# A change to a kernel

A Trainium2 kernel in Tile for eight cores. Each change is traced through the code before it is run; then its result is given, and at the end why.

## The inputs

From the reference program:

~~~python
kernel_name = 'mk_flamingo_gated_d1_seqx_r4_252ca5'
~~~

The reference program's inputs, by name, type and shape, before any split over the cores:

~~~text
x: bfloat16 [16, 100, 512]
ctx_2048: bfloat16 [16, 361, 512]
g_xattn: bfloat16 [1]
g_ffn: bfloat16 [1]
L0_xattn_Wq: bfloat16 [512, 512]
L0_xattn_Wk: bfloat16 [512, 512]
L0_xattn_Wv: bfloat16 [512, 512]
L0_ffn_router_w: bfloat16 [8, 512]
L0_ffn_w_gate_up: bfloat16 [8, 512, 2048]
L0_ffn_w_down: bfloat16 [8, 1024, 512]
L0_ffn_shared_gate_up: bfloat16 [512, 2048]
L0_ffn_shared_down: bfloat16 [1024, 512]
~~~

## The kernel

This version passes the check below.

~~~python
from concourse import bass, mybir
from concourse.masks import make_identity
BF = mybir.dt.bfloat16
F32 = mybir.dt.float32
I32 = mybir.dt.int32
AF = mybir.ActivationFunctionType
OP = mybir.AluOpType
AX = mybir.AxisListType.X
RG = [list(range(8))]
CORES = ("core_a", "core_b", "hbm")
NB = 2
N = 100
M = 361
D = 512
H = 32
E = 8
CAP = 48
S = E * CAP
MT = [(0, 121), (121, 120), (241, 120)]
ACT_EXP_LN_SET = "natural_log_exp_and_others"
SAFE_NORM2 = 240.0
def input_shard_spec():
    return {"x": (CORES, None, None), "ctx_2048": (CORES, None, None)}
def kernel(tc, ins, outs):
    nc = tc.nc
    out = outs[0]
    pid = nc.partition_id()
    with (
        tc.sbuf_pool(name="cst", bufs=1) as cst,
        tc.sbuf_pool(name="wk", bufs=2) as wk,
        tc.sbuf_pool(name="fb", bufs=1) as fb,
        tc.psum_pool(name="ps", bufs=1) as ps,
    ):
        _kernel(tc, nc, ins, out, pid, cst, wk, fb, ps)
def _kernel(tc, nc, ins, out, pid, cst, wk, fb, ps):
    V, A, G, T = nc.vector, nc.scalar, nc.gpsimd, nc.tensor
    ET = mybir.EngineType
    Wk, Wv = ins["L0_xattn_Wk"], ins["L0_xattn_Wv"]
    wk_n = cst.tile([128, 4, D], BF, name="wk_n", tag="wkn")
    wv_n = cst.tile([128, 4, D], BF, name="wv_n")
    wq_n = cst.tile([128, 4, D], BF, name="wq_n", tag="wqn")
    x_n = cst.tile([N, NB, D], BF, name="x_n")
    c_n = cst.tile([128, 6, D], BF, name="c_n", tag="early")
    r_n = cst.tile([E, D], BF, name="r_n")
    gx = cst.tile([128, 2], BF, name="gx")
    ctx = ins["ctx_2048"].rearrange("b m d -> (b m) d")
    def halves(w, s):
        return w.rearrange("(c p s) i -> s p c i", p=128, s=2)[s]
    nc.sync.dma_start(out=x_n[:], in_=ins["x"].rearrange("b n d -> n b d"))
    nc.sync.dma_start(out=wq_n[:], in_=ins["L0_xattn_Wq"].rearrange("(c p) i -> p c i", p=128))
    nc.sync.dma_start(out=wk_n[:, 0:2], in_=halves(Wk, 0))
    nc.sync.dma_start(out=wk_n[:, 2:4], in_=halves(Wv, 0))
    nc.sync.dma_start(out=c_n[:, 0:3], in_=ctx[0:384].rearrange("(t p) d -> p t d", p=128))
    nc.sync.dma_start(out=wv_n[:, 0:2], in_=halves(Wk, 1))
    nc.sync.dma_start(out=wv_n[:, 2:4], in_=halves(Wv, 1))
    nc.sync.dma_start(out=c_n[:, 3:5], in_=ctx[384:640].rearrange("(t p) d -> p t d", p=128))
    nc.sync.dma_start(out=c_n[:82, 5], in_=ctx[640:722])
    nc.sync.dma_start(out=r_n[:], in_=ins["L0_ffn_router_w"][:, :])
    nc.sync.dma_start(out=gx[:, 0:1], in_=ins["g_xattn"][:].unsqueeze(0).to_broadcast([128, 1]))
    nc.sync.dma_start(out=gx[:, 1:2], in_=ins["g_ffn"][:].unsqueeze(0).to_broadcast([128, 1]))
    sgu = cst.tile([128, 4, 2048], BF, name="sgu", tag="sgu")
    sdn = cst.tile([128, 8, D], BF, name="sdn")
    egu = cst.tile([128, 4, 2048], BF, name="egu")
    edn = cst.tile([128, 8, D], BF, name="edn")
    nc.sync.dma_start(out=sgu[:], in_=ins["L0_ffn_shared_gate_up"].rearrange("(a p) f -> p a f", p=128))
    nc.sync.dma_start(out=sdn[:], in_=ins["L0_ffn_shared_down"].rearrange("(a p) f -> p a f", p=128))
    nc.sync.dma_start(out=egu[:], in_=ins["L0_ffn_w_gate_up"][bass.ds(pid, 1)].rearrange("o (a p) f -> p (o a) f", p=128))
    nc.sync.dma_start(out=edn[:], in_=ins["L0_ffn_w_down"][bass.ds(pid, 1)].rearrange("o (a p) f -> p (o a) f", p=128))
    with tc.manual_schedule(engines={ET.PE, ET.Activation, ET.DVE, ET.Pool}):
        _compute(tc, nc, ins, out, cst, wk, fb, ps, V, A, G, T, wk_n, wv_n, wq_n, x_n, c_n, r_n, gx, sgu, sdn, egu, edn)
def _compute(tc, nc, ins, out, cst, wk, fb, ps, V, A, G, T, wk_n, wv_n, wq_n, x_n, c_n, r_n, gx, sgu, sdn, egu, edn):
    A.preload_act_table_set(ACT_EXP_LN_SET)
    def mtile(shape, dt):
        return ps.tile(shape, dt, name="m", tag="m", bufs=3)
    def stile(shape, dt):
        return ps.tile(shape, dt, name="s", tag="s", bufs=2)
    ones = cst.tile([128, D], BF, name="ones")
    V.memset(ones[:], 1.0)
    ident = cst.tile([128, 128], BF, name="ident")
    make_identity(nc, ident[:])
    eps6 = cst.tile([128, 1], F32, name="eps6")
    eps5 = cst.tile([128, 1], F32, name="eps5")
    V.memset(eps6[:], 1e-6)
    V.memset(eps5[:], 1e-5)
    pidx = cst.tile([128, 1], I32, name="pidx")
    G.iota(pidx[:], pattern=[[0, 1]], base=0, channel_multiplier=1)
    blk = cst.tile([128, 8, 16], BF, name="blk")
    ones8 = ones[:, :128].rearrange("p (a b) -> p a b", a=8)
    G.affine_select(blk[:], ones8, pattern=[[-16, 8], [0, 16]], compare_op=OP.is_ge, fill=0.0, base=0, channel_multiplier=1)
    G.affine_select(blk[:], blk[:], pattern=[[16, 8], [0, 16]], compare_op=OP.is_ge, fill=0.0, base=15, channel_multiplier=-1)
    ones4 = ones[:].rearrange("p (a b) -> p a b", a=4)
    ssel = cst.tile([128, 4, 32], BF, name="ssel")
    G.affine_select(ssel[:], ones4[:, :, :32], pattern=[[128, 4], [-16, 32]], compare_op=OP.is_ge, fill=0.0, base=0, channel_multiplier=1)
    G.affine_select(ssel[:], ssel[:], pattern=[[-128, 4], [16, 32]], compare_op=OP.is_ge, fill=0.0, base=15, channel_multiplier=-1)
    bsel = cst.tile([32, 4, 128], BF, name="bsel")
    G.affine_select(bsel[:], ones4[:32], pattern=[[128, 4], [1, 128]], compare_op=OP.is_ge, fill=0.0, base=0, channel_multiplier=-16)
    G.affine_select(bsel[:], bsel[:], pattern=[[-128, 4], [-1, 128]], compare_op=OP.is_ge, fill=0.0, base=15, channel_multiplier=16)
    va = cst.tile([128, 3, NB, H, 17], BF, name="va")
    for mt in range(3):
        G.memset(va[:, mt, :, :, 16:17], 1.0)
    pball = cst.tile([128, 13, 832], BF, name="pball")
    G.memset(pball[:, :, 800:832], 0.0)
    nk = cst.tile([128, NB, M], BF, name="nk")
    nq = cst.tile([128, NB, 2 * N], BF, name="nq")
    tri = cst.tile([N, N], BF, name="tri")
    G.affine_select(tri[:], ones[:N, :N], pattern=[[1, N]], compare_op=OP.is_gt, fill=0.0, base=0, channel_multiplier=-1)
    iota_c = cst.tile([N, CAP], BF, name="iota_c")
    G.iota(iota_c[:], pattern=[[1, CAP]], base=1, channel_multiplier=0, allow_small_or_imprecise_dtypes=True)
    wdesc = cst.tile([N, E], F32, name="wdesc")
    G.iota(wdesc[:], pattern=[[-1, E]], base=E, channel_multiplier=0, allow_small_or_imprecise_dtypes=True)
    warm = mtile([128, D], F32)
    for _ in range(7):
        T.matmul(warm[:], ones[:, :128], ones[:], start=True, stop=True)
    wkT = cst.tile([128, 4, D], BF, name="wkT")
    wvT = cst.tile([128, 4, D], BF, name="wvT")
    wqT = cst.tile([128, 4, D], BF, name="wqT")
    rwT = cst.tile([128, 4, E], BF, name="rwT")
    cT = cst.tile([128, 4, NB * M], BF, name="cT")
    xT = cst.tile([128, 4, NB, N], BF, name="xT")
    qbd = cst.tile([128, NB, 4, 2, N], BF, name="qbd")
    kT = cst.tile([128, NB, 4, M], BF, name="kT")
    def keep_warm(n):
        for _ in range(n):
            w = mtile([128, D], F32)
            T.matmul(w[:], ones[:, :128], ones[:], start=True, stop=True)
    def transpose_half(dst, src, h, tile, eng):
        p = tile([128, 2, D], BF)
        for k in range(2):
            for c in range(4):
                T.transpose(p[:, k, c * 128:(c + 1) * 128], src[:, c, (2 * h + k) * 128:(2 * h + k + 1) * 128], ident[:])
        if eng is A:
            A.copy(dst[:, 2 * h:2 * h + 2], p[:])
        else:
            V.tensor_copy(dst[:, 2 * h:2 * h + 2], p[:])
    def ln_apply(src, dst, st):
        mv = wk.tile([N, 2], F32, name="ln_mv")
        rs = wk.tile([N, 1], F32, name="ln_rs")
        V.bn_aggr(mv[:], st)
        A.activation(rs[:], mv[:, 1:2], AF.Ln, bias=eps5[:N])
        A.activation(rs[:], rs[:], AF.Exp, scale=-0.5)
        return mv, rs
    def k_proj(w, b, mt):
        m0, sz = MT[mt]
        c0 = b * M + m0
        p = mtile([128, D], F32)
        for k in range(4):
            T.matmul(p[:sz], cT[:, k, c0:c0 + sz], w[:, k, :], start=k == 0, stop=k == 3)
        return p
    def otile1(shape, dt):
        return ps.tile(shape, dt, name="o", tag="o", bufs=1)
    def squares(raw, shape):
        t = wk.tile(shape, BF, name="sq", bufs=4)
        A.activation(t[:], raw, AF.Square)
        return t
    def head_sum(p, sq):
        T.matmul(p, blk[:].rearrange("p h i -> p (h i)"), sq, start=True, stop=True)
    def rms(p, shape):
        ln = wk.tile(shape, F32, name="lnr")
        r = wk.tile(shape, F32, name="rr", bufs=4)
        A.activation(ln[:], p, AF.Ln, bias=eps6[:], scale=1.0 / 16)
        A.activation(r[:], ln[:], AF.Exp, scale=-0.5)
        return r
    def note_sq(acc, ap, shape, first):
        if first:
            G.tensor_mul(acc, ap, ap)
            return
        t = wk.tile(shape, BF, name=f"nsq{len(shape)}")
        G.tensor_mul(t[:], ap, ap)
        G.tensor_add(acc, acc, t[:])
    class KP:
        def __init__(self, b, cp):
            self.b, self.cs = b, (2 * cp, 2 * cp + 1)
        def proj(self, wide=False):
            if wide:
                s = stile([128, 2, 512], F32)
                self.raw = [s[:, 0, :M], s[:, 1, :M]]
            else:
                self.raw = [mtile([128, M], F32)[:] for _ in range(2)]
            for raw, c in zip(self.raw, self.cs):
                for k in range(4):
                    T.matmul(raw, wkT[:, k, c * 128:(c + 1) * 128], cT[:, k, self.b * M:self.b * M + M], start=k == 0, stop=k == 3)
        def square(self):
            self.sq = [squares(raw, [128, M]) for raw in self.raw]
        def ss(self):
            self.r = []
            for i, t in enumerate((otile1, mtile)):
                p = t([128, M], F32)
                head_sum(p[:], self.sq[i][:])
                self.r.append(rms(p[:], [128, M]))
        def mul(self):
            for raw, c, r in zip(self.raw, self.cs, self.r):
                dst = kT[:, self.b, c]
                V.tensor_tensor(dst, raw, r[:], op=OP.mult)
    class K1:
        def __init__(self):
            self.kr = cst.tile([128, 4, M], BF, name="kr1", tag="wqn")
            self.sq = cst.tile([128, 4, M], BF, name="sq1", tag="wkn")
        def proj(self, c):
            p = mtile([128, M], F32)
            for k in range(4):
                T.matmul(p[:], wkT[:, k, c * 128:(c + 1) * 128], cT[:, k, M:2 * M], start=k == 0, stop=k == 3)
            V.tensor_copy(self.kr[:, c], p[:])
            G.tensor_mul(self.sq[:, c], self.kr[:, c], self.kr[:, c])
        def ss(self):
            p = otile1([32, M], F32)
            for c in range(4):
                T.matmul(p[:], ssel[:, c, :], self.sq[:, c], start=c == 0, stop=c == 3)
            ln = wk.tile([32, M], F32, name="lnc")
            self.r = wk.tile([32, M], BF, name="rc1")
            A.activation(ln[:], p[:], AF.Ln, bias=eps6[:32], scale=1.0 / 16)
            A.activation(self.r[:], ln[:], AF.Exp, scale=-0.5)
        def mul(self, c):
            rb = mtile([128, M], F32)
            T.matmul(rb[:], bsel[:, c, :], self.r[:], start=True, stop=True)
            V.tensor_tensor(kT[:, 1, c], self.kr[:, c], rb[:], op=OP.mult)
    def v_evac(p, b, mt, eng):
        sz = MT[mt][1]
        o, i = va[:sz, mt, b, :, 0:16], p[:sz].rearrange("p (h d) -> p h d", d=16)
        if eng is A:
            A.copy(o, i)
        else:
            V.tensor_copy(o, i)
    def note_k(b, cp):
        for c in (2 * cp, 2 * cp + 1):
            note_sq(nk[:, b], kT[:, b, c], [128, M], c == 0)
    def note_q(i):
        for c in (2 * i, 2 * i + 1):
            note_sq(nq[:], qbd[:, :, c].rearrange("p b j n -> p b (j n)"), [128, NB, 2 * N], c == 0)
    def do_flag():
        mx = wk.tile([128, 3], F32, name="bmx")
        for i, (t, cols) in enumerate(((nk[:, 0], M), (nk[:, 1], M), (nq[:].rearrange("p b f -> p (b f)"), 4 * N))):
            p = mtile([128, 4 * N], F32)
            head_sum(p[:, :cols], t)
            V.reduce_max(mx[:, i:i + 1], p[:, :cols], axis=AX)
        indb = wk.tile([128, 3], BF, name="indb")
        V.tensor_scalar(indb[:], mx[:], SAFE_NORM2, None, op0=OP.is_gt)
        return flag_load(indb[:], 128, 3, "safe")
    def flag_load(ind, rows, cols, name):
        p = mtile([128, D], F32)
        T.matmul(p[:1, :cols], ones[:rows, 0:1], ind, start=True, stop=True)
        fl = wk.tile([1, 1], F32, name="fl")
        fli = cst.tile([1, 1], I32, name=f"fli_{name}")
        V.reduce_sum(fl[:], p[:1, :cols], axis=AX)
        V.tensor_copy(fli[:], fl[:])
        return nc.values_load(fli[:], min_val=0, max_val=512)
    x1 = cst.tile([N, NB, D], F32, name="x1")
    st2 = cst.tile([N, NB, 2, 6], F32, name="st2")
    xn2 = cst.tile([N, NB, D], BF, name="xn2")
    xn2T = cst.tile([128, NB, 4, N], BF, name="xn2T")
    tg = cst.tile([128, 2], F32, name="tg")
    units = [(b, cp, gp, mt) for b in range(NB) for cp in range(2) for gp in range(2) for mt in range(3)]
    pb = {}
    otile = {}
    def scores(u):
        b, cp, gp, mt = units[u]
        m0, sz = MT[mt]
        s = stile([128, 2, 512], F32)
        for c2 in range(2):
            for g2 in range(2):
                g = 2 * gp + g2
                c = 2 * cp + c2
                r = slice(32 * g, 32 * g + 32)
                T.matmul(s[:sz, g2, c2 * 200:c2 * 200 + 200], kT[r, b, c, m0:m0 + sz],
                         qbd[r, b, c].rearrange("p j n -> p (j n)"), start=True, stop=True)
        pb[u] = pball[:, u % 13, :]
        A.activation(pb[u][:sz, 0:800].rearrange("p (a f) -> p a f", a=2), s[:sz, :, 0:400], AF.Exp, scale=0.25)
    def av(grp):
        b, cp, gp, _ = units[3 * grp]
        if gp == 0:
            otile[b, cp] = ps.tile([128, 16, 17], F32, name="o", tag="o", bufs=1)
        o = otile[b, cp]
        for c2 in range(2):
            for g2 in range(2):
                for j in range(2):
                    hl = 8 * c2 + 2 * (2 * gp + g2) + j
                    i0 = g2 * 400 + c2 * 200 + j * 100
                    for mt in range(3):
                        sz = MT[mt][1]
                        T.matmul(o[:, hl, :], pb[3 * grp + mt][:sz, i0:i0 + 128], va[:sz, mt, b, 16 * cp + hl, :],
                                 start=mt == 0, stop=mt == 2)
    def o_evac(b, cp):
        o = otile[b, cp]
        cs = slice(cp * 256, cp * 256 + 256)
        rc = wk.tile([N, 16], F32, name="rc")
        at = wk.tile([N, 256], F32, name="at")
        V.reciprocal(rc[:], o[:N, :, 16])
        V.tensor_mul(at[:].rearrange("p (h d) -> p h d", d=16), o[:N, :, 0:16], rc[:].unsqueeze(2).to_broadcast([N, 16, 16]))
        V.scalar_tensor_tensor(x1[:, b, cs], at[:], tg[:N, 0:1], x_n[:, b, cs], op0=OP.mult, op1=OP.add)
        V.bn_stats(st2[:, b, cp], x1[:, b, cs])
    def attention_exact():
        q8 = qbd[:].rearrange("p b c j n -> p (b c) j n")
        k8 = kT[:].rearrange("p b c m -> p (b c) m")
        v8 = va[:].rearrange("p t b (c h) d -> p t (b c) h d", h=8)
        x8 = x_n[:].rearrange("p b (c f) -> p (b c) f", f=128)
        y8 = x1[:].rearrange("p b (c f) -> p (b c) f", f=128)
        with tc.For_i(0, 8, 1) as i:
            sm = fb.tile([N, 8], F32, name="fsm")
            qf = fb.tile([128, 2, N], BF, name="fq")
            kf = fb.tile([128, M], BF, name="fk")
            V.tensor_copy(qf[:], q8[:, bass.ds(i, 1)].rearrange("p o j n -> p (o j) n"))
            V.tensor_copy(kf[:], k8[:, bass.ds(i, 1)].rearrange("p o m -> p (o m)"))
            o = otile1([128, 8, 16], F32)
            for hl in range(8):
                r = slice(32 * (hl // 2), 32 * (hl // 2) + 32)
                p = mtile([128, D], F32)
                T.matmul(p[:N, :M], qf[r, hl % 2, :], kf[r], start=True, stop=True)
                mx = fb.tile([N, 1], F32, name="fmx")
                V.reduce_max(mx[:], p[:N, :M], axis=AX)
                A.mul(mx[:], mx[:], -0.25)
                pe = fb.tile([N, M], BF, name="fpe")
                A.activation(pe[:], p[:N, :M], AF.Exp, scale=0.25, bias=mx[:], accum_out=sm[:, hl:hl + 1])
                pt = mtile([128, 3, 128], BF)
                pts = fb.tile([128, 3, 128], BF, name="fpts")
                for mt in range(3):
                    m0, sz = MT[mt]
                    T.transpose(pt[:sz, mt, :N], pe[:, m0:m0 + sz], ident[:N, :N])
                V.tensor_copy(pts[:120, :, :N], pt[:120, :, :N])
                V.tensor_copy(pts[96:121, 0, :N], pt[96:121, 0, :N])
                for mt in range(3):
                    sz = MT[mt][1]
                    T.matmul(o[:N, hl, :], pts[:sz, mt, :N], v8[:sz, mt, bass.ds(i, 1), hl, 0:16].rearrange("p o d -> p (o d)"),
                             start=mt == 0, stop=mt == 2)
            at = fb.tile([N, 8, 16], F32, name="fat")
            V.reciprocal(sm[:], sm[:])
            V.tensor_mul(at[:], o[:N], sm[:].unsqueeze(2).to_broadcast([N, 8, 16]))
            V.scalar_tensor_tensor(y8[:, bass.ds(i, 1), :].rearrange("p o f -> p (o f)"), at[:].rearrange("p h d -> p (h d)"), tg[:N, 0:1],
                                   x8[:, bass.ds(i, 1), :].rearrange("p o f -> p (o f)"), op0=OP.mult, op1=OP.add)
        for b in range(NB):
            for cp in range(2):
                V.bn_stats(st2[:, b, cp], x1[:, b, cp * 256:cp * 256 + 256])
    mask = cst.tile([N, NB, E], BF, name="mask")
    cm = cst.tile([N, NB, E], BF, name="cm")
    sel = cst.tile([N, NB, E, CAP], BF, name="sel")
    selT = cst.tile([128, 3, NB, N], BF, name="selT")
    xs = cst.tile([N, NB, D], BF, name="xs")
    R = {}
    def router_ln(b):
        R[b, "ln"] = ln_apply(x1[:, b], xn2[:, b], st2[:, b])
    def router_xn(b):
        mv, rs = R[b, "ln"]
        V.tensor_scalar(xn2[:, b], x1[:, b], mv[:, 0:1], rs[:], op0=OP.subtract, op1=OP.mult)
        p = mtile([128, 4, 128], BF)
        for k in range(4):
            T.transpose(p[:, k, :N], xn2[:, b, k * 128:(k + 1) * 128], ident[:N, :N])
        V.tensor_copy(xn2T[:, b], p[:, :, :N])
    def router_logits(b):
        p = mtile([128, D], F32)
        for k in range(4):
            T.matmul(p[:N, :E], xn2T[:, b, k, :], rwT[:, k, :], start=k == 0, stop=k == 3)
        mx = wk.tile([N, 1], F32, name="mx")
        V.reduce_max(mx[:], p[:N, :E], axis=AX)
        gate = wk.tile([N, 1], F32, name="gate")
        A.activation(gate[:], mx[:], AF.Exp, scale=-1.0)
        w = wk.tile([N, E], F32, name="w")
        V.scalar_tensor_tensor(w[:], p[:N, :E], mx[:], wdesc[:], op0=OP.is_equal, op1=OP.mult)
        wm = wk.tile([N, 1], F32, name="wm")
        V.reduce_max(wm[:], w[:], axis=AX)
        V.tensor_scalar(mask[:, b], w[:], wm[:], None, op0=OP.is_equal)
        R[b, "gate"] = gate
    def router_pos(b):
        gate = R[b, "gate"]
        pp = mtile([128, D], F32)
        if b:
            T.matmul(pp[:N, :E], ones[:N, :N], mask[:, 0], start=True, stop=False)
        T.matmul(pp[:N, :E], tri[:], mask[:, b], start=b == 0, stop=True)
        V.tensor_scalar(gate[:], gate[:], 1.0, None, op0=OP.add)
        V.reciprocal(gate[:], gate[:])
        V.tensor_scalar(xs[:, b], xn2[:, b], gate[:], None, op0=OP.mult)
        V.scalar_tensor_tensor(cm[:, b], pp[:N, :E], 1.0, mask[:, b], op0=OP.add, op1=OP.mult)
        V.tensor_tensor(sel[:, b], iota_c[:].unsqueeze(1).to_broadcast([N, E, CAP]),
                        cm[:, b].unsqueeze(2).to_broadcast([N, E, CAP]), op=OP.is_equal)
    def router_selT(b):
        pt = mtile([128, 4, 128], BF)
        for s in range(3):
            T.transpose(pt[:, s, :N], sel[:, b].rearrange("p e c -> p (e c)")[:, s * 128:(s + 1) * 128], ident[:N, :N])
        V.tensor_copy(selT[:, :, b, :], pt[:, 0:3, :N])
    gu0 = cst.tile([128, 8, 2, N], BF, name="gu0")
    hs = cst.tile([128, 8, NB, N], BF, name="hs")
    def shared0(j):
        p = mtile([128, 2, N], F32)
        for u in range(2):
            f0 = u * 1024 + j * 128
            for k in range(4):
                T.matmul(p[:, u], sgu[:, k, f0:f0 + 128], xn2T[:, 0, k, :], start=k == 0, stop=k == 3)
        V.tensor_copy(gu0[:, j], p[:])
    st1 = wk.tile([N, NB, 6], F32, name="st1")
    mv1 = wk.tile([N, NB, 2], F32, name="mv1")
    rs1 = wk.tile([N, NB], F32, name="rs1")
    xn = cst.tile([N, NB, D], BF, name="xn")
    for b in range(NB):
        V.bn_stats(st1[:, b], x_n[:, b])
    for b in range(NB):
        V.bn_aggr(mv1[:, b], st1[:, b])
    A.activation(rs1[:], mv1[:, :, 1], AF.Ln, bias=eps5[:N])
    A.activation(rs1[:], rs1[:], AF.Exp, scale=-0.5)
    par_i = cst.tile([128, 1], I32, name="par_i")
    V.tensor_scalar(par_i[:], pidx[:], 4, 1, op0=OP.logical_shift_right, op1=OP.bitwise_and)
    par = cst.tile([128, 2], F32, name="par")
    V.tensor_copy(par[:, 1:2], par_i[:])
    V.tensor_scalar(par[:, 0:1], par[:, 1:2], -1.0, 1.0, op0=OP.mult, op1=OP.add)
    for b in range(NB):
        V.tensor_scalar(xn[:, b], x_n[:, b], mv1[:, b, 0:1], rs1[:, b:b + 1], op0=OP.subtract, op1=OP.mult)
    transpose_half(wqT, wq_n, 0, mtile, V)
    transpose_half(wqT, wq_n, 1, mtile, A)
    p = mtile([128, 4, 2, 128], BF)
    for b in range(NB):
        for k in range(4):
            T.transpose(p[:, k, b, :N], xn[:, b, k * 128:(k + 1) * 128], ident[:N, :N])
    V.tensor_copy(xT[:], p[:, :, :, :N])
    transpose_half(wkT, wk_n, 0, otile1, V)
    transpose_half(wkT, wk_n, 1, mtile, A)
    class Q:
        def __init__(self, i):
            self.i = i
        def proj(self, tile):
            self.raw = tile([128, 2, NB * N], F32)
            for c2 in range(2):
                c = 2 * self.i + c2
                for k in range(4):
                    T.matmul(self.raw[:, c2], wqT[:, k, c * 128:(c + 1) * 128], xT[:, k].rearrange("p b n -> p (b n)"), start=k == 0, stop=k == 3)
            self.sq = squares(self.raw[:].rearrange("p c n -> p (c n)"), [128, 400])
        def ss(self, tile):
            p = tile([128, 400], F32)
            head_sum(p[:], self.sq[:])
            self.r = rms(p[:], [128, 400])
        def mul(self):
            r = self.r[:].rearrange("p (c b n) -> p c b n", c=2, b=NB)
            for c2 in range(2):
                for j in range(2):
                    V.scalar_tensor_tensor(qbd[:, :, 2 * self.i + c2, j, :], self.raw[:, c2].rearrange("p (b n) -> p b n", b=NB),
                                           par[:, j:j + 1], r[:, c2], op0=OP.mult, op1=OP.mult)
    def c_tr(t, eng):
        sz = 128 if t < 5 else 82
        p = mtile([128, 4, 128], BF)
        for k in range(4):
            T.transpose(p[:, k, :sz], c_n[:sz, t, k * 128:(k + 1) * 128], ident[:sz, :sz])
        o = cT[:, :, t * 128:t * 128 + sz]
        if eng is A:
            A.copy(o, p[:, :, :sz])
        else:
            V.tensor_copy(o, p[:, :, :sz])
    def wv_tr(i):
        transpose_half(wvT, wv_n, i, mtile, V)
    q = [Q(0), Q(1)]
    kp = [KP(0, cp) for cp in range(2)]
    k1 = K1()
    q[0].proj(stile)
    for t in range(3):
        c_tr(t, V)
    q[0].ss(mtile)
    kp[0].proj(wide=True)
    kp[0].square()
    q[0].mul()
    note_q(0)
    wv_tr(0)
    kp[0].ss()
    kp[0].mul()
    note_k(0, 0)
    q[1].proj(mtile)
    scores(0)
    st = {}
    def vp(b, mt):
        st["v", b, mt] = k_proj(wvT, b, mt)
    def ve(b, mt):
        v_evac(st["v", b, mt], b, mt, V)
    def tanh_g():
        A.activation(tg[:], gx[:], AF.Exp, scale=2.0)
        V.tensor_scalar(tg[:], tg[:], 1.0, None, op0=OP.add)
        V.reciprocal(tg[:], tg[:])
        V.tensor_scalar(tg[:], tg[:], -2.0, 1.0, op0=OP.mult, op1=OP.add)
    def rw():
        pr = mtile([128, 4, 128], BF)
        for k in range(4):
            T.transpose(pr[:, k, :E], r_n[:, k * 128:(k + 1) * 128], ident[:E, :E])
        V.tensor_copy(rwT[:], pr[:, :, :E])
    flags = {}
    def flag():
        flags["safe"] = do_flag()
    fill = {
        0: [lambda: q[1].ss(otile1), lambda: wv_tr(1)],
        1: [q[1].mul, lambda: note_q(1), kp[1].proj, kp[1].square],
        2: [lambda: c_tr(3, V), lambda: c_tr(4, V), kp[1].ss],
        3: [kp[1].mul, lambda: vp(0, 0), lambda: ve(0, 0)],
        4: [lambda: c_tr(5, V), lambda: k1.proj(0), tanh_g],
        5: [lambda: vp(0, 1), lambda: ve(0, 1)],
        6: [lambda: k1.proj(1)],
        7: [lambda: k1.proj(2)],
        8: [lambda: k1.proj(3), lambda: note_k(0, 1)],
        9: [lambda: vp(0, 2), lambda: ve(0, 2)],
        10: [k1.ss, lambda: vp(1, 0), lambda: ve(1, 0)],
        11: [lambda: k1.mul(0), lambda: k1.mul(1), lambda: av(0), lambda: k1.mul(2), lambda: k1.mul(3)],
        12: [lambda: note_k(1, 0), lambda: note_k(1, 1), lambda: av(1), lambda: o_evac(0, 0), lambda: keep_warm(1)],
        13: [lambda: vp(1, 1), lambda: ve(1, 1)],
        14: [lambda: av(2), lambda: keep_warm(1)],
        15: [lambda: vp(1, 2), lambda: ve(1, 2)],
        16: [lambda: av(3), lambda: o_evac(0, 1), lambda: keep_warm(1)],
        17: [rw, lambda: router_ln(0), lambda: keep_warm(3)],
        18: [lambda: av(4), lambda: router_xn(0), lambda: keep_warm(2)],
        19: [lambda: router_logits(0), lambda: keep_warm(2)],
        20: [lambda: av(5), lambda: o_evac(1, 0), lambda: shared0(0)],
        21: [lambda: router_pos(0), lambda: shared0(1)],
        22: [lambda: av(6), lambda: shared0(2)],
        23: [flag, lambda: router_selT(0), lambda: shared0(3)],
    }
    for f in fill[0]:
        f()
    for u in range(1, 24):
        scores(u)
        for f in fill[u]:
            f()
    av(7)
    o_evac(1, 1)
    shared0(4)
    with tc.If(flags["safe"] > 0):
        attention_exact()
        router_ln(0)
        router_xn(0)
        router_logits(0)
        router_pos(0)
        router_selT(0)
        for j in range(5):
            shared0(j)
    router_ln(1)
    shared0(5)
    router_xn(1)
    shared0(6)
    router_logits(1)
    shared0(7)
    def shared1(j):
        p = ps.tile([128, 2, N], F32, name="o", tag="o", bufs=1) if j % 2 else mtile([128, 2, N], F32)
        for u in range(2):
            f0 = u * 1024 + j * 128
            for k in range(4):
                T.matmul(p[:, u], sgu[:, k, f0:f0 + 128], xn2T[:, 1, k, :], start=k == 0, stop=k == 3)
        sl = wk.tile([128, S], F32, name="sl")
        A.activation(sl[:, :N], p[:, 0], AF.Silu)
        V.tensor_mul(hs[:, j, 1], sl[:, :N], p[:, 1])
    def shared_silu0():
        for q in range(2):
            js = slice(4 * q, 4 * q + 4)
            sl = wk.tile([128, 4, N], BF, name="sl0")
            A.activation(sl[:], gu0[:, js, 0], AF.Silu)
            G.tensor_mul(hs[:, js, 0], sl[:], gu0[:, js, 1])
    shared1(0)
    router_pos(1)
    shared1(1)
    snd = cst.tile([128, E, 4, CAP], BF, name="snd")
    rcv = cst.tile([128, E, 4, CAP], BF, name="rcv")
    for kk in range(2):
        p = stile([128, 2, 512], F32)
        for k2 in range(2):
            k = 2 * kk + k2
            for b in range(NB):
                T.matmul(p[:, k2, :S], xs[:, b, k * 128:(k + 1) * 128], sel[:, b].rearrange("p e c -> p (e c)"), start=b == 0, stop=b == 1)
            o, i = snd[:, :, k, :], p[:, k2, :S].rearrange("p (e c) -> p e c", c=CAP)
            if k2:
                A.copy(o, i)
            else:
                V.tensor_copy(o, i)
    with tc.collective(replica_groups=RG, shared_outs=[rcv[:]], sems=1) as cc:
        (rs,) = cc.sems
        inc = cc.remote_dma_broadcast_einops(rcv[:].rearrange("p r k c -> p r (k c)"), snd[:].rearrange("p r k c -> p r (k c)"),
                                             remote_sem=rs, rearrange="R p S c -> S p R c")
        cc.wait_inc(rs, inc, acquire=[rcv[:]])
    shared_silu0()
    for j in range(2, 8):
        shared1(j)
    router_selT(1)
    for b in range(NB):
        y = mtile([N, D], F32)
        for j in range(8):
            T.matmul(y[:], hs[:, j, b], sdn[:, j, :], start=j == 0, stop=j == 7)
        V.scalar_tensor_tensor(x1[:, b], y[:], tg[:N, 1:2], x1[:, b], op0=OP.mult, op1=OP.add)
    he = cst.tile([128, 8, S], BF, name="he", tag="early")
    for j in range(8):
        s = stile([128, 2, 512], F32)
        for u in range(2):
            f0 = u * 1024 + j * 128
            for k in range(4):
                T.matmul(s[:, u, :S], egu[:, k, f0:f0 + 128], rcv[:, :, k, :], start=k == 0, stop=k == 3)
        sl = wk.tile([128, S], F32, name="sl")
        A.activation(sl[:], s[:, 0, :S], AF.Silu)
        V.tensor_mul(he[:, j, :], sl[:], s[:, 1, :S])
    ret = []
    def down(c):
        p = mtile([128, S], F32)
        for j in range(8):
            T.matmul(p[:], edn[:, j, c * 128:(c + 1) * 128], he[:, j, :], start=j == 0, stop=j == 7)
        so = cst.tile([128, E, CAP], BF, name=f"so{c}")
        ro = cst.tile([128, E, CAP], BF, name=f"ro{c}")
        A.copy(so[:].rearrange("p e c -> p (e c)"), p[:])
        with tc.collective(replica_groups=RG, shared_outs=[ro[:]], sems=1) as cc:
            (rs,) = cc.sems
            inc = cc.remote_dma_broadcast_einops(ro[:], so[:], remote_sem=rs, rearrange="R p S c -> S p R c")
            cc.wait_inc(rs, inc, acquire=[ro[:]])
        ret.append(ro)
    ytile = {}
    allfs = cst.tile([N, 2, 8, NB, 256], BF, name="allfs", tag="sgu")
    def combine(c):
        hf = c // 2
        if c % 2 == 0:
            ytile[hf] = stile([N, NB, 256], F32)
        y = ytile[hf]
        pt = mtile([128, 3, 128], BF)
        flat = ret[c][:].rearrange("p e c -> p (e c)")
        for s in range(3):
            T.transpose(pt[:, s, :], flat[:, s * 128:(s + 1) * 128], ident[:])
        os = wk.tile([128, 3, 128], BF, name="os")
        V.tensor_copy(os[:], pt[:])
        for b in range(NB):
            for s in range(3):
                T.matmul(y[:, b, (c % 2) * 128:(c % 2) * 128 + 128], selT[:, s, b, :], os[:, s, :], start=s == 0, stop=s == 2)
    def final(hf):
        f0 = hf * 256
        fin = cst.tile([N, NB, 256], BF, name=f"fin{hf}")
        allf = allfs[:, hf]
        V.scalar_tensor_tensor(fin[:], ytile[hf][:], tg[:N, 1:2], x1[:, :, f0:f0 + 256], op0=OP.mult, op1=OP.add)
        with tc.collective(replica_groups=RG, shared_outs=[allf], sems=1) as cc:
            (rs,) = cc.sems
            inc = cc.remote_dma_broadcast_einops(allf.rearrange("p r b d -> p r (b d)"), fin[:].rearrange("p b d -> p (b d)"),
                                                 remote_sem=rs, repeat="R p f -> S p R f")
            cc.wait_inc(rs, inc, acquire=[allf])
        nc.sync.dma_start(out=out.rearrange("b n d -> n b d")[:, :, f0:f0 + 256], in_=allf.rearrange("p r b d -> p (r b) d"))
    down(0)
    down(1)
    down(2)
    down(3)
    combine(0)
    combine(1)
    final(0)
    combine(2)
    combine(3)
    final(1)
~~~

## The check

Each version is built for the chip and then run in the instruction-level simulator with its race detector on. The run must end, and the outputs must be finite and agree with the reference within bounds. A version can fail by a data race, a semaphore race, a deadlock, NaN or inf, wrong values, a read of memory that it has not written, or a refusal by the build. The simulator fills memory that was never written with NaN and refuses most reads of bytes that still belong to an earlier tile. Tile gives a tile its slot at its first write; tiles of one tag take their slots in the order in which the code first writes them, while other ready work may be reordered; a deadlock over slots is found when the kernel is built. The race detector takes semaphore waits and drains, with what follows from them, as order. Queue order serves between TensorE's matmuls and transposes, except in the row-tile case below; on another engine it does not order a compute instruction's write after an earlier compute instruction's read, whatever the distance. It also counts as data races, when nothing orders them, two engines on one PSUM bank and 32-partition quadrant, reads included; two matmuls from different row tiles of one tiling mode into one bank and quadrant; and two Pool instructions in which different Q7 cores both read or both write the same 16 partitions, the cores being counted from each operand's start partition. A wait on an engine's compute instruction covers its earlier compute instructions. Most reads of SBUF or PSUM bytes last written under another tensor's name are refused, padding included.

## Change 1, to the kernel above

~~~diff
--- before.py
+++ after.py
@@ -98,7 +98,7 @@
     va = cst.tile([128, 3, NB, H, 17], BF, name="va")
     for mt in range(3):
         G.memset(va[:, mt, :, :, 16:17], 1.0)
-    pball = cst.tile([128, 13, 832], BF, name="pball")
+    pball = cst.tile([128, 10, 832], BF, name="pball")
     G.memset(pball[:, :, 800:832], 0.0)
     nk = cst.tile([128, NB, M], BF, name="nk")
     nq = cst.tile([128, NB, 2 * N], BF, name="nq")
@@ -262,7 +262,7 @@
                 r = slice(32 * g, 32 * g + 32)
                 T.matmul(s[:sz, g2, c2 * 200:c2 * 200 + 200], kT[r, b, c, m0:m0 + sz],
                          qbd[r, b, c].rearrange("p j n -> p (j n)"), start=True, stop=True)
-        pb[u] = pball[:, u % 13, :]
+        pb[u] = pball[:, u % 10, :]
         A.activation(pb[u][:sz, 0:800].rearrange("p (a f) -> p a f", a=2), s[:sz, :, 0:400], AF.Exp, scale=0.25)
     def av(grp):
         b, cp, gp, _ = units[3 * grp]
@@ -376,13 +376,16 @@
         V.tensor_copy(selT[:, :, b, :], pt[:, 0:3, :N])
     gu0 = cst.tile([128, 8, 2, N], BF, name="gu0")
     hs = cst.tile([128, 8, NB, N], BF, name="hs")
-    def shared0(j):
+    def shared0(j, eng=None):
         p = mtile([128, 2, N], F32)
         for u in range(2):
             f0 = u * 1024 + j * 128
             for k in range(4):
                 T.matmul(p[:, u], sgu[:, k, f0:f0 + 128], xn2T[:, 0, k, :], start=k == 0, stop=k == 3)
-        V.tensor_copy(gu0[:, j], p[:])
+        if eng is A:
+            A.copy(gu0[:, j], p[:])
+        else:
+            V.tensor_copy(gu0[:, j], p[:])
     st1 = wk.tile([N, NB, 6], F32, name="st1")
     mv1 = wk.tile([N, NB, 2], F32, name="mv1")
     rs1 = wk.tile([N, NB], F32, name="rs1")
@@ -479,38 +482,38 @@
     fill = {
         0: [lambda: q[1].ss(otile1), lambda: wv_tr(1)],
         1: [q[1].mul, lambda: note_q(1), kp[1].proj, kp[1].square],
-        2: [lambda: c_tr(3, V), lambda: c_tr(4, V), kp[1].ss],
-        3: [kp[1].mul, lambda: vp(0, 0), lambda: ve(0, 0)],
-        4: [lambda: c_tr(5, V), lambda: k1.proj(0), tanh_g],
-        5: [lambda: vp(0, 1), lambda: ve(0, 1)],
-        6: [lambda: k1.proj(1)],
+        2: [kp[1].ss, lambda: vp(0, 0)],
+        3: [kp[1].mul, lambda: ve(0, 0), lambda: vp(0, 1), lambda: ve(0, 1), lambda: c_tr(3, V), lambda: c_tr(4, V)],
+        4: [lambda: c_tr(5, V), lambda: k1.proj(0)],
+        5: [lambda: vp(0, 2), lambda: ve(0, 2), tanh_g],
+        6: [lambda: av(0), lambda: k1.proj(1)],
         7: [lambda: k1.proj(2)],
         8: [lambda: k1.proj(3), lambda: note_k(0, 1)],
-        9: [lambda: vp(0, 2), lambda: ve(0, 2)],
-        10: [k1.ss, lambda: vp(1, 0), lambda: ve(1, 0)],
-        11: [lambda: k1.mul(0), lambda: k1.mul(1), lambda: av(0), lambda: k1.mul(2), lambda: k1.mul(3)],
-        12: [lambda: note_k(1, 0), lambda: note_k(1, 1), lambda: av(1), lambda: o_evac(0, 0), lambda: keep_warm(1)],
-        13: [lambda: vp(1, 1), lambda: ve(1, 1)],
-        14: [lambda: av(2), lambda: keep_warm(1)],
-        15: [lambda: vp(1, 2), lambda: ve(1, 2)],
-        16: [lambda: av(3), lambda: o_evac(0, 1), lambda: keep_warm(1)],
-        17: [rw, lambda: router_ln(0), lambda: keep_warm(3)],
-        18: [lambda: av(4), lambda: router_xn(0), lambda: keep_warm(2)],
-        19: [lambda: router_logits(0), lambda: keep_warm(2)],
-        20: [lambda: av(5), lambda: o_evac(1, 0), lambda: shared0(0)],
-        21: [lambda: router_pos(0), lambda: shared0(1)],
-        22: [lambda: av(6), lambda: shared0(2)],
-        23: [flag, lambda: router_selT(0), lambda: shared0(3)],
+        9: [lambda: av(1), lambda: o_evac(0, 0), lambda: vp(1, 0), k1.ss],
+        10: [lambda: ve(1, 0), lambda: k1.mul(0), lambda: k1.mul(1), lambda: k1.mul(2), lambda: k1.mul(3), lambda: keep_warm(1)],
+        11: [lambda: note_k(1, 0), lambda: note_k(1, 1), lambda: vp(1, 1), lambda: ve(1, 1)],
+        12: [lambda: av(2), lambda: keep_warm(1)],
+        13: [lambda: vp(1, 2), lambda: ve(1, 2)],
+        14: [lambda: keep_warm(2), rw],
+        15: [lambda: av(3), lambda: o_evac(0, 1), lambda: keep_warm(1)],
+        16: [lambda: router_ln(0), lambda: keep_warm(2)],
+        17: [lambda: router_xn(0), lambda: keep_warm(2)],
+        18: [lambda: av(4), lambda: router_logits(0)],
+        19: [lambda: shared0(0), flag],
+        20: [lambda: shared0(1), lambda: router_pos(0)],
+        21: [lambda: av(5), lambda: o_evac(1, 0), lambda: shared0(2)],
+        22: [lambda: shared0(3), lambda: router_selT(0)],
+        23: [lambda: av(6)],
     }
-    for f in fill[0]:
-        f()
-    for u in range(1, 24):
-        scores(u)
+    for u in range(24):
+        if u < 23:
+            scores(u + 1)
         for f in fill[u]:
             f()
     av(7)
     o_evac(1, 1)
-    shared0(4)
+    for j in range(4, 8):
+        shared0(j, A)
     with tc.If(flags["safe"] > 0):
         attention_exact()
         router_ln(0)
@@ -518,14 +521,11 @@
         router_logits(0)
         router_pos(0)
         router_selT(0)
-        for j in range(5):
+        for j in range(8):
             shared0(j)
     router_ln(1)
-    shared0(5)
     router_xn(1)
-    shared0(6)
     router_logits(1)
-    shared0(7)
     def shared1(j):
         p = ps.tile([128, 2, N], F32, name="o", tag="o", bufs=1) if j % 2 else mtile([128, 2, N], F32)
         for u in range(2):
@@ -546,17 +546,15 @@
     shared1(1)
     snd = cst.tile([128, E, 4, CAP], BF, name="snd")
     rcv = cst.tile([128, E, 4, CAP], BF, name="rcv")
-    for kk in range(2):
-        p = stile([128, 2, 512], F32)
-        for k2 in range(2):
-            k = 2 * kk + k2
-            for b in range(NB):
-                T.matmul(p[:, k2, :S], xs[:, b, k * 128:(k + 1) * 128], sel[:, b].rearrange("p e c -> p (e c)"), start=b == 0, stop=b == 1)
-            o, i = snd[:, :, k, :], p[:, k2, :S].rearrange("p (e c) -> p e c", c=CAP)
-            if k2:
-                A.copy(o, i)
-            else:
-                V.tensor_copy(o, i)
+    for k in range(4):
+        p = (otile1 if k == 3 else mtile)([128, S], F32)
+        for b in range(NB):
+            T.matmul(p[:], xs[:, b, k * 128:(k + 1) * 128], sel[:, b].rearrange("p e c -> p (e c)"), start=b == 0, stop=b == 1)
+        o, i = snd[:, :, k, :], p[:].rearrange("p (e c) -> p e c", c=CAP)
+        if k % 2:
+            A.copy(o, i)
+        else:
+            V.tensor_copy(o, i)
     with tc.collective(replica_groups=RG, shared_outs=[rcv[:]], sems=1) as cc:
         (rs,) = cc.sems
         inc = cc.remote_dma_broadcast_einops(rcv[:].rearrange("p r k c -> p r (k c)"), snd[:].rearrange("p r k c -> p r (k c)"),
@@ -571,6 +569,38 @@
         for j in range(8):
             T.matmul(y[:], hs[:, j, b], sdn[:, j, :], start=j == 0, stop=j == 7)
         V.scalar_tensor_tensor(x1[:, b], y[:], tg[:N, 1:2], x1[:, b], op0=OP.mult, op1=OP.add)
+    ovt = cst.tile([N, NB, E], F32, name="ovt")
+    ovi = wk.tile([N, NB, E], BF, name="ovi")
+    V.tensor_scalar(ovi[:], cm[:], float(CAP), None, op0=OP.is_gt)
+    over = flag_load(ovi[:].rearrange("p b e -> p (b e)"), N, NB * E, "over")
+    def overflow():
+        xsT = fb.tile([128, 4, NB, N], BF, name="oxT")
+        hx = fb.tile([128, 8, NB, N], BF, name="ohx")
+        V.tensor_scalar(ovt[:], ovi[:], tg[:N, 1:2], None, op0=OP.mult)
+        for b in range(NB):
+            p = mtile([128, 4, 128], BF)
+            for k in range(4):
+                T.transpose(p[:, k, :N], xs[:, b, k * 128:(k + 1) * 128], ident[:N, :N])
+            V.tensor_copy(xsT[:, :, b, :], p[:, :, :N])
+        with tc.For_i(0, E, 1) as e:
+            nc.sync.dma_start(out=sgu[:], in_=ins["L0_ffn_w_gate_up"][bass.ds(e, 1)].rearrange("o (a p) f -> p (o a) f", p=128))
+            nc.sync.dma_start(out=sdn[:], in_=ins["L0_ffn_w_down"][bass.ds(e, 1)].rearrange("o (a p) f -> p (o a) f", p=128))
+            for j in range(8):
+                p = mtile([128, 2, NB * N], F32)
+                for u in range(2):
+                    f0 = u * 1024 + j * 128
+                    for k in range(4):
+                        T.matmul(p[:, u], sgu[:, k, f0:f0 + 128], xsT[:, k].rearrange("p b n -> p (b n)"), start=k == 0, stop=k == 3)
+                sl = fb.tile([128, NB * N], F32, name="osl")
+                A.activation(sl[:], p[:, 0], AF.Silu)
+                V.tensor_mul(hx[:, j].rearrange("p b n -> p (b n)"), sl[:], p[:, 1])
+            for b in range(NB):
+                y = mtile([N, D], F32)
+                for j in range(8):
+                    T.matmul(y[:], hx[:, j, b], sdn[:, j, :], start=j == 0, stop=j == 7)
+                V.scalar_tensor_tensor(x1[:, b], y[:], ovt[:, b, bass.ds(e, 1)], x1[:, b], op0=OP.mult, op1=OP.add)
+    with tc.If(over > 0):
+        overflow()
     he = cst.tile([128, 8, S], BF, name="he", tag="early")
     for j in range(8):
         s = stile([128, 2, 512], F32)
@@ -624,8 +654,8 @@
     down(0)
     down(1)
     down(2)
+    combine(0)
     down(3)
-    combine(0)
     combine(1)
     final(0)
     combine(2)
~~~

### Trace

1. The diff, in order:
 - `pball` drops from 13 to 10 slots, indexed `u % 10`.
 - `shared0` gains an engine argument; with A it evacuates an m bank by `A.copy`.
 - `fill` is reordered (tags m, o, s; `va`, `kT`, `cT`; flag moved to 19), and the loop issues `scores(u + 1)` before `fill[u]`.
 - `shared0(4..7, A)` now sits before the If, and the If redoes all eight.
 - `snd` is filled through m, m, m, o banks instead of s pairs.
 - New are `ovt`, `ovi`, a second flag, and `overflow()` under an If (sgu, sdn, fb tiles, x1).
 - `combine(0)` goes ahead of `down(3)`.

2. `pball` ring. Is a slot overwritten before its `av`? Unit u overwrites unit u-10, so `av(g)` must be issued before `scores(3g+10)`.
 - `av(0)` is in fill 6, after scores(7); limit 10.
 - `av(1)` is in fill 9, after scores(10); limit 13.
 - `av(2)` is in fill 12, after 13; limit 16.
 - `av(3)` is in fill 15, after 16; limit 19.
 - `av(4)` is in fill 18, after 19; limit 22.
 - `av(5)`, after 22, has limit 25; `av(6)` and `av(7)` have none.
 All three units of each group are already written: for `av(1)`, units 3 to 5 precede scores(10). Reads reach column 700+128 = 828, covered by `G.memset(pball[:, :, 800:832], 0.0)`. Rows read are the unit's own `sz`, written by its own Exp. The ring holds.

3. `kT` and `qbd` ahead of the earlier scores.
 - scores(1) now precedes fill 0; it needs c = 0, 1 of batch 0, written by `kp[0].mul()` and `q[0].mul()` before the loop.
 - scores(6), issued at u=5, needs c = 2, 3: `q[1].mul` is in fill 1 and `kp[1].mul` in fill 3.
 - scores(12), issued at u=11, needs batch 1: all four `k1.mul` are in fill 10.
 No read goes ahead of its writer.

4. `cT`, `wvT` and `va`. `vp(0,0)` to `vp(0,2)` read columns 0:361, and `c_tr(0..2)` wrote 0:384. `wv_tr(1)` in fill 0 precedes `vp(0,0)` in fill 2. `k1.proj(0)` reads 361:722; `c_tr(3)` and `c_tr(4)` are in fill 3 and `c_tr(5)` heads fill 4. `ve(0,2)` in fill 5 precedes `av(0)`. For batch 1 the last is `ve(1,2)` in fill 13, before `av(4)`. `tanh_g` in fill 5 precedes `o_evac(0,0)` in fill 9. All written.

5. Tag m, three banks, with PE, ACT, DVE and Pool kept in written order. Can PE wait for a slot freed only behind itself?
 - `q[1].proj(mtile)` holds one until `q[1].mul`, which opens fill 1; `wv_tr(1)` uses another briefly.
 - `kp[1].proj` holds two until fill 3. In fill 2 `kp[1].ss` takes the third, freed by the ACT Ln; `vp(0,0)` then takes it. All three are held at scores(4), which uses s.
 - In fill 3 `kp[1].mul` and `ve(0,0)` free them before `vp(0,1)` needs one.
 - `vp(1,0)` in fill 9 holds one until `ve(1,0)` opens fill 10; `k1.ss` uses o.
 No cycle.

6. Tag o, one bank. Fill 6 `av(0)` opens it and fill 9 evacuates it after `av(1)`; `k1.ss` with `otile1` comes later in the same fill. The next pairs are fills 12 to 15, 18 to 21, and 23 to the last `o_evac(1, 1)`. Nothing printed between these opens an o tile: `flag`, `router_pos` and `shared0` use m. For s, scores(u+1) needs the Exp of u-1, earlier on ACT. `q[0].raw` and the wide kp raw are released before scores(0) and scores(1) respectively. No deadlock.

7. PSUM conflicts. In `scores`, bank g2 is written only from row tile 2gp+g2 within a unit, and a reused slot has its Exp between. `rw` after `keep_warm(2)` lands a K=8 transpose where a K=128 matmul may have written unread; these are not different row tiles of one mode. The `shared0` groups are sequential in a bank, so clearing bits for u=1 leaves u=0's data, as the Trainium skill states of `first_mm` in PSUM. No conflict.

8. Router and flag. `x1[:, 0]` is complete after fill 15; ln, xn, logits and pos follow in 16, 17, 18, 20; `rw` in 14 precedes logits; selT comes in 22. `flag` in 19 reads `nk` and `nq`, whose last notes are in fill 11. Its value is loaded earlier than its If; each engine waits for DVE's write, and that DVE work depends only on earlier PE matmuls. `R[0,"gate"]` uses two wk slots: the If's second gate takes the other slot, and the third, for batch 1, follows the first one's last read. Closed.

9. `shared0(j, A)`: ACT reads fp32 PSUM and writes bf16 SBUF, which is legal. `gu0` is read only in `shared_silu0`, later. In the If the range is 8, matching the copies made before it.

10. `snd`. `[128, 384]` F32 is 1536 bytes, one bank. k=3 uses o, last held by `shared1(1)` and freed by its `tensor_mul`. k=0..3 cover all of `snd` before the collective.

11. Overflow flag. `cm` holds at most 200, exact in bf16; both batches are written by `router_pos`. `ovi` is `[100, 16]`, and the matmul uses `ones[:100, 0:1]`. Each token has one chosen expert, barring ties that `wdesc` breaks, so the sum is at most 200, under `max_val=512`. The passing version has no path for tokens beyond CAP, yet agrees, so the branch is presumably not taken on these inputs; the build still sees it.

12. Body of `overflow()`. `xsT` and `hx` are fully written before being read. `p` is 2*200*4 = 1600 bytes, `y` 2048 bytes: one bank each. `sgu` and `sdn` are overwritten under their own names after the last shared matmul; `allfs` takes the sgu slot only in `final`. `ovt` is written in the branch before its use. `ovt[:, b, bass.ds(e, 1)]` is a `[100, 1]` pointer scalar at a register offset. Other DVE operands already use `bass.ds(i, 1)`, though as tensors; for the scalar form the Trainium skill does not say. No printed line refuses it. No collective is inside, so cores that branch differently do not wait on each other; the rcv send precedes the If.

13. Space. fb grows by 1600+3200+800 = 5600 bytes and `ovt` and `ovi` by about 200, while `pball` frees 3*832*2 = 4992. Net growth is under 1 KiB. A rough total is cst 164 KB, wk 30 KB, fb 9 KB, about 203,000 bytes against about 212,800. It fits.

14. Tail. `combine(0)` waits for `ro0`, which needs only peers' `down(0)`, earlier on every core. `ytile[0]` sits in s, and `down(3)` uses m. No cycle.

15. Weighing. No fault is established. The riskiest access is the ten-slot ring, closed by `av(1)` coming before scores(13) and its peers in step 2. What remains is the build's view of the register-offset scalar. The forecast is a pass.

Verdict before the run: it passes the check (chance of passing: 84 in 100).

### Result

The version passed the check.

## Why change 1 passed

A near version deadlocked:

~~~text
concourse.bass_interp.DeadlockException: Deadlock detected!
Tile m_452 (needed by I-453, InstMatmult from kernel.py::439) is waiting for a slot of tag 'm' (without tag= or offset=, a tile's tag is its name) of pool 'ps' (bufs=3); all of that tag's slots are held by m_415, m_416, m_447.
If the tiles on a line above must be live at the same time, raise bufs= for their tag or give some of them another tag.
Core 0, ins I-454, InstMatmult from kernel.py::439 deadlocked waiting for instruction I-453, InstMatmult from kernel.py::439 to start in instruction I-454
[cut]
~~~

From that version to this one:

~~~diff
--- before.py
+++ after.py
@@ -483,6 +483,6 @@
         0: [lambda: q[1].ss(otile1), lambda: wv_tr(1)],
         1: [q[1].mul, lambda: note_q(1), kp[1].proj, kp[1].square],
-        2: [kp[1].ss, lambda: vp(0, 0), lambda: c_tr(3, V)],
-        3: [kp[1].mul, lambda: ve(0, 0), lambda: vp(0, 1), lambda: c_tr(4, V), lambda: ve(0, 1)],
+        2: [kp[1].ss, lambda: vp(0, 0)],
+        3: [kp[1].mul, lambda: ve(0, 0), lambda: vp(0, 1), lambda: ve(0, 1), lambda: c_tr(3, V), lambda: c_tr(4, V)],
         4: [lambda: c_tr(5, V), lambda: k1.proj(0)],
         5: [lambda: vp(0, 2), lambda: ve(0, 2), tanh_g],
~~~

The easiest place to break was the three-slot tag `m` in fills 2 and 3. `kp[1].proj` holds two `m` tiles until `kp[1].mul`, which opens fill 3. `kp[1].ss` uses the third until the ACT `Ln` has read it, and `vp(0, 0)` then takes it until `ve(0, 0)`. All three are full, and only DVE work in fill 3 frees them.

The line that keeps it right is `3: [kp[1].mul, lambda: ve(0, 0), lambda: vp(0, 1), lambda: ve(0, 1), lambda: c_tr(3, V), lambda: c_tr(4, V)]`. On that line both `c_tr` calls ask for their `m` tiles after the releases, and fill 2 no longer asks for a fourth.

The near version put `c_tr(3, V)` in fill 2, behind `vp(0, 0)`. Its message has `m_452` wanting a slot held by `m_415`, `m_416`, `m_447`. By the written order these are the two `kp[1].proj` tiles (consecutive numbers) and the `vp(0, 0)` tile (its four matmuls fill the numbers up to `m_452`), and I-453 is the first transpose of `c_tr(3, V)`. Under `tc.manual_schedule` the DVE copy of `c_tr(3, V)` stands ahead of `kp[1].mul`, so nothing can free a slot. The rule is in the message (bufs=3) and the code's written order. The build finds this cycle, so no program reaches a chip.

The trace in hindsight. The forecast was right. Step 5 decided it: it counted all three `m` slots held at scores(4) and freed by `kp[1].mul` and `ve(0,0)` before the next request. Recounted: the ring limits are 3g+10, reads end at column 828, 1536 and 1600 bytes each fit one bank, and fb grows by 5600 while `pball` frees 4992.

Step 15 ranked the ten-slot ring as riskiest, whereas the near version broke on tag `m`. Step 11's "presumably not taken" and step 12's register-offset scalar rested on a guess. The pass settles that the build accepts `ovt[:, b, bass.ds(e, 1)]`; whether the overflow arm ran, and its values, are not shown.

To carry over. When a manually ordered schedule is rearranged, list for each bounded PSUM tag which tiles are live at every new tile request, and check that some holder's last reader stands earlier in its engine's written order than the work that depends on that request.
